# A change to a kernel

A Trainium2 kernel in Tile for eight cores. Each change is traced through the code before it is run; then its result is given, and at the end why.

## The inputs

From the reference program:

~~~python
kernel_name = 'mk_adaln_d1_jaxref_r4_1923bd'
~~~

The reference program's inputs, by name, type and shape, before any split over the cores:

~~~text
L0_attn_x: bfloat16 [2, 2048, 256]
L0_attn_Wq: bfloat16 [2, 128, 256]
L0_attn_Wk: bfloat16 [128, 256]
L0_attn_Wv: bfloat16 [128, 256]
L0_attn_Wo: bfloat16 [256, 256]
L0_ffn_Wg: bfloat16 [256, 8]
L0_ffn_bg: bfloat16 [8]
L0_ffn_Wt: bfloat16 [256, 1]
L0_ffn_bt: bfloat16 [1]
L0_ffn_W1: bfloat16 [8, 256, 1024]
L0_ffn_b1: bfloat16 [8, 1024]
L0_ffn_W2: bfloat16 [8, 1024, 256]
L0_ffn_b2: bfloat16 [8, 256]
L0_c: bfloat16 [2, 256]
L0_wmod: bfloat16 [256, 1536]
~~~

## The kernel

This version passes the check below.

~~~python
from contextlib import ExitStack
import numpy as np
import ml_dtypes
import concourse.bass as bass
from concourse import mybir
BF = mybir.dt.bfloat16
F32 = mybir.dt.float32
ACT = mybir.ActivationFunctionType
OP = mybir.AluOpType
AX = mybir.AxisListType
PSUM = bass.MemoryType.PSUM
NOSYNC = mybir.DependencyInfo(mybir.DependencyClass.NoSync, mybir.DependencyReason.DATA)
SYNC = mybir.DependencyInfo(mybir.DependencyClass.Sync, mybir.DependencyReason.DATA)
def input_shard_spec():
    return {"L0_attn_x": ("core_a", None, None), "L0_c": ("core_a", None)}
def _tables():
    hs = 128
    i = np.arange(hs // 2)
    theta = 10000.0 ** (-4.0 * i.astype(np.float32) / hs)
    tab = np.zeros((4, 128, 3, 512), np.float32)
    p = np.arange(128)
    for j in range(4):
        t = (512 * np.arange(4)[:, None] + 4 * p[None, :] + j).reshape(-1)
        ang = t[None, :].astype(np.float32) * theta[:, None].astype(np.float32)
        cos, sin = np.cos(ang), np.sin(ang)
        tab[j, 0::2, 0], tab[j, 1::2, 0] = cos, cos
        tab[j, 0::2, 1], tab[j, 1::2, 1] = -sin, sin
        for jp in range(4):
            tab[j, :, 2, jp * 128:(jp + 1) * 128] = (4 * p[:, None] + jp) <= (4 * p[None, :] + j)
    eye = np.eye(128, dtype=np.float32)
    swap = eye.reshape(128, 64, 2)[:, :, ::-1].reshape(128, 128)
    ident = np.concatenate([eye, swap], axis=1)
    bf = ml_dtypes.bfloat16
    return tab.reshape(4, 128, 1536).astype(bf), ident.astype(bf)
def kernel(tc, ins, outs):
    nc = tc.nc
    out = outs[0]
    x = ins["L0_attn_x"]
    tab_np, ident_np = _tables()
    tab_d = nc.inline_tensor(tab_np, name="ropemask")
    ident_d = nc.inline_tensor(ident_np, name="identswap")
    j = nc.sync.partition_id() % 4
    es = ExitStack()
    with es:
        cst = es.enter_context(tc.sbuf_pool(name="cst", bufs=1))
        sm = es.enter_context(tc.sbuf_pool(name="sm", bufs=2))
        ps = es.enter_context(tc.tile_pool(name="ps", bufs=1, space=PSUM))
        def big(name):
            return ps.tile([128, 4, 256], F32, name=name, tag="S", bufs=2)
        def mid(shape, dt, name):
            return ps.tile(shape, dt, name=name, tag="O", bufs=2)
        def misc(shape, dt, name):
            return ps.tile(shape, dt, name=name, tag="misc", bufs=2)
        es.enter_context(tc.manual_schedule())
        b4 = (nc.vector.partition_id() // 4) * 4
        nc.scalar.preload_act_table_set("natural_log_exp_and_others")
        cT = cst.tile([128, 2], BF, name="cT")
        ident = cst.tile([128, 256], BF, name="ident")
        wmod = cst.tile([128, 2, 1536], BF, name="wmod")
        wmv = ins["L0_wmod"].rearrange("(t p) n -> p t n", p=128)
        wq = cst.tile([128, 4, 256], BF, name="wq")
        xt = cst.tile([128, 4, 256], BF, name="xt")
        tab = cst.tile([128, 3, 512], BF, name="tab")
        wo = cst.tile([128, 2, 256], BF, name="wo")
        wgt = cst.tile([128, 2, 9], BF, name="wgt")
        bgt = cst.tile([1, 9], BF, name="bgt")
        b1r = cst.tile([64, 128], BF, name="b1r")
        b2t = cst.tile([8, 256], BF, name="b2t")
        xv = x[0].rearrange("(s p k) d -> p s k d", s=4, p=128, k=4)
        nc.scalar.dma_start(out=ident[:], in_=ident_d[:, :])
        nc.scalar.dma_start(out=wq[:, 2, :], in_=ins["L0_attn_Wk"][:, :])
        nc.scalar.dma_start(out=wq[:, 3, :], in_=ins["L0_attn_Wv"][:, :])
        for a in range(2):
            nc.sync.dma_start(out=xt[:, 2 * a:2 * a + 2, :],
                              in_=xv[:, 2 * a:2 * a + 2, bass.ds(j, 1), :].rearrange("p s k d -> p s (k d)"))
        nc.sync.dma_start(out=wmod[:, :, 0:512], in_=wmv[:, :, 0:512])
        nc.sync.dma_start(out=tab[:], in_=tab_d[bass.ds(j, 1), :, :].rearrange("o p n -> p (o n)"))
        nc.sync.dma_start(out=wmod[:, :, 512:1536], in_=wmv[:, :, 512:1536])
        nc.gpsimd.dma_start(out=cT[:], in_=ins["L0_c"].rearrange("o (t p) -> p (o t)", p=128))
        nc.gpsimd.dma_start(out=wq[:, 0:2, :], in_=ins["L0_attn_Wq"].rearrange("h k d -> k h d"))
        epst = cst.tile([128, 1], F32, name="epst")
        nc.vector.memset(epst[:], 1e-5)
        nhalf = cst.tile([128, 1], F32, name="nhalf")
        nc.gpsimd.memset(nhalf[:], -0.5)
        ones = cst.tile([128, 128], BF, name="ones")
        nc.gpsimd.memset(ones[:], 1.0)
        Vc = cst.tile([128, 4, 4, 130], BF, name="Vc")
        nc.gpsimd.memset(Vc[:, :, :, 128:129], 1.0)
        nc.gpsimd.dma_start(out=wgt[:, :, 0:8], in_=ins["L0_ffn_Wg"].rearrange("(t p) n -> p t n", p=128))
        nc.gpsimd.dma_start(out=wgt[:, :, 8:9], in_=ins["L0_ffn_Wt"].rearrange("(t p) n -> p t n", p=128))
        nc.gpsimd.dma_start(out=bgt[:, 0:8], in_=ins["L0_ffn_bg"].rearrange("(o e) -> o e", o=1))
        nc.gpsimd.dma_start(out=bgt[:, 8:9], in_=ins["L0_ffn_bt"].rearrange("(o e) -> o e", o=1))
        nc.gpsimd.dma_start(out=wo[:], in_=ins["L0_attn_Wo"].rearrange("(t p) n -> p t n", p=128))
        nc.gpsimd.dma_start(out=b1r[:], in_=ins["L0_ffn_b1"].rearrange("e (f p) -> (e f) p", p=128))
        nc.gpsimd.dma_start(out=b2t[:], in_=ins["L0_ffn_b2"][:, :])
        W1 = [cst.tile([128, 2, 1024], BF, name=f"w1_{e}") for e in range(8)]
        W2 = [cst.tile([128, 8, 256], BF, name=f"w2_{e}") for e in range(8)]
        def load_w1(e):
            return nc.sync.dma_start(out=W1[e][:], in_=ins["L0_ffn_W1"][e].rearrange("(t p) f -> p t f", p=128))
        def load_w2(e):
            return nc.sync.dma_start(out=W2[e][:], in_=ins["L0_ffn_W2"][e].rearrange("(t p) d -> p t d", p=128))
        idn = ident[:, 0:128]
        swp = ident[:, 128:256]
        Kc = cst.tile([128, 4, 4, 128], BF, name="Kc")
        qT = cst.tile([128, 4, 2, 128], BF, name="qT")
        kv = [cst.tile([128, 256], BF, name=f"kv{s}") for s in range(4)]
        evr = [cst.tile([128, 8, 256], BF, name=f"evr{s}") for s in range(4)]
        fin = [cst.tile([128, 8, 256], BF, name=f"fin{s}") for s in range(4)]
        res = [cst.tile([128, 256], BF, name=f"res{s}") for s in range(4)]
        x1 = cst.tile([128, 4, 256], F32, name="x1")
        h2T = [cst.tile([128, 2, 256], BF, name=f"h2T{a}") for a in range(2)]
        acc = cst.tile([128, 4, 256], F32, name="acc")
        cc = es.enter_context(tc.collective(
            replica_groups=[list(range(8))],
            shared_outs=[t[:] for t in evr] + [t[:] for t in fin], sems=8))
        ce = sm.tile([128, 2], F32, name="ce")
        nc.scalar.activation(ce[:], cT[:], ACT.Exp, scale=-1.0)
        nc.vector.tensor_scalar_add(ce[:], ce[:], 1.0)
        nc.vector.reciprocal(ce[:], ce[:])
        sc = cst.tile([128, 2], BF, name="sc")
        nc.vector.tensor_mul(sc[:], cT[:], ce[:])
        wT = cst.tile([128, 2, 7, 128], BF, name="wT")
        def transpose_w(ws, lo, dt):
            pw = ps.tile([128, 4, 128], BF, name="pw", tag="S", bufs=2)
            for i, w in enumerate(ws):
                nc.tensor.transpose(pw[:, i, :], wq[:, w if w < 4 else w - 4, dt * 128:(dt + 1) * 128], idn if w < 4 else swp)
            nc.scalar.copy(out=wT[:, dt, lo:lo + len(ws), :], in_=pw[:, 0:len(ws), :])
        for dt in range(2):
            transpose_w((2, 6, 3), 0, dt)
        modc = cst.tile([128, 12], F32, name="modc")
        def mod_cols(cols):
            pm = misc([128, 8], F32, "pm")
            for i, col in enumerate(cols):
                for t in range(2):
                    nc.tensor.matmul(pm[:, i:i + 1], lhsT=wmod[:, t, col:col + 128], rhs=sc[:, t:t + 1],
                                     start=(t == 0), stop=(t == 1))
            return pm
        mv = cst.tile([128, 4, 2], F32, name="mv")
        lv = cst.tile([128, 4], F32, name="lv")
        rstd = cst.tile([128, 4], F32, name="rstd")
        xn = cst.tile([128, 4, 256], BF, name="xn")
        hT = [cst.tile([128, 2, 256], BF, name=f"hT{a}") for a in range(2)]
        def rope_mm(wi, wsi, a, tag="S"):
            pk = ps.tile([128, 2, 256], F32, name="pk", tag=tag, bufs=2)
            for v, w in enumerate((wi, wsi)):
                for dt in range(2):
                    nc.tensor.matmul(pk[:, v, :], lhsT=wT[:, dt, w, :], rhs=hT[a][:, dt, :], start=(dt == 0), stop=(dt == 1))
            return pk
        def rope_mul(pk, a):
            ra = sm.tile([128, 256], BF, name="ra")
            rb = sm.tile([128, 256], BF, name="rb")
            nc.vector.tensor_mul(ra[:], pk[:, 0, :], tab[:, 0, a * 256:(a + 1) * 256])
            nc.vector.tensor_mul(rb[:], pk[:, 1, :], tab[:, 1, a * 256:(a + 1) * 256])
            return ra, rb
        sts = [None] * 4
        def ln_stats(s):
            sts[s] = sm.tile([128, 6], F32, name="st", bufs=4)
            nc.vector.bn_stats(out=sts[s][:], in_=xt[:, s, :])
        def ln_rstd(a):
            for s in (2 * a, 2 * a + 1):
                nc.vector.bn_aggr(out=mv[:, s, :], in_=sts[s][:])
            sl = slice(2 * a, 2 * a + 2)
            nc.scalar.activation(lv[:, sl], mv[:, sl, 1], ACT.Ln, bias=epst[:])
            nc.scalar.activation(rstd[:, sl], lv[:, sl], ACT.Exp, scale=-0.5)
        def ln_apply(a):
            for s in (2 * a, 2 * a + 1):
                nc.vector.tensor_scalar(out=xn[:, s, :], in0=xt[:, s, :], scalar1=mv[:, s, 0:1],
                                        scalar2=rstd[:, s:s + 1], op0=OP.subtract, op1=OP.mult)
        def h_transpose(a):
            pt = mid([128, 2, 256], BF, "pt")
            for i in range(2):
                for dt in range(2):
                    nc.tensor.transpose(pt[:, dt, i * 128:(i + 1) * 128], xn[:, 2 * a + i, dt * 128:(dt + 1) * 128], idn)
            return pt
        def h_evac(a, pt):
            nc.scalar.activation(hT[a][:, 0, :], pt[:, 0, :], ACT.Identity, bias=modc[:, 0:1], scale=modc[:, 2:3])
            nc.vector.tensor_scalar(out=hT[a][:, 1, :], in0=pt[:, 1, :], scalar1=modc[:, 3:4], scalar2=modc[:, 1:2],
                                    op0=OP.mult, op1=OP.add)
        def v_mm(a):
            pv = misc([128, 2, 128], F32, "pv")
            for i in range(2):
                for dt in range(2):
                    nc.tensor.matmul(pv[:, i, :], lhsT=hT[a][:, dt, i * 128:(i + 1) * 128], rhs=wT[:, dt, 2, :],
                                     start=(dt == 0), stop=(dt == 1))
            return pv
        triggers = []
        def send_kv(a, pk, pv):
            for i in range(2):
                nc.scalar.copy(out=kv[2 * a + i][:, 128:256], in_=pv[:, i, :])
            ra, rb = rope_mul(pk, a)
            for i in range(2):
                s = 2 * a + i
                nc.vector.tensor_add(kv[s][:, 0:128], ra[:, i * 128:(i + 1) * 128], rb[:, i * 128:(i + 1) * 128])
                inc = cc.remote_dma_broadcast_einops(evr[s][:], kv[s][:], remote_sem=cc.sems[s], repeat="R p f -> S p R f")
                triggers.append(cc.last_trigger)
                cc.wait_inc(cc.sems[s], inc, acquire=[evr[s][:]])
        def q_rope(a, h, pq):
            ra, rb = rope_mul(pq, a)
            nc.vector.tensor_add(qT[:, 2 * a:2 * a + 2, h, :], ra[:].rearrange("p (s t) -> p s t", s=2),
                                 rb[:].rearrange("p (s t) -> p s t", s=2))
        gt = cst.tile([128, 4], F32, name="gt")
        gu = cst.tile([128, 4], F32, name="gu")
        gc = cst.tile([128, 4], F32, name="gc")
        wog = cst.tile([128, 2, 256], BF, name="wog")
        dg = cst.tile([128, 2, 128], BF, name="dg")
        woT = cst.tile([128, 2, 256], BF, name="woT")
        gbb = cst.tile([128, 256], BF, name="gbb")
        b1T = cst.tile([128, 64], F32, name="b1T")
        b2g = cst.tile([8, 256], BF, name="b2g")
        ln_stats(0)
        ln_stats(1)
        ln_rstd(0)
        for dt in range(2):
            transpose_w((0, 1, 4, 5), 3, dt)
        ln_apply(0)
        pm = mod_cols((0, 128, 256, 384))
        pt = h_transpose(0)
        ln_stats(2)
        nc.vector.tensor_copy(modc[:, 0:2], pm[:, 0:2])
        nc.vector.tensor_scalar_add(modc[:, 2:4], pm[:, 2:4], 1.0)
        h_evac(0, pt)
        ln_stats(3)
        ln_rstd(1)
        pk = rope_mm(0, 1, 0)
        pv = v_mm(0)
        send_kv(0, pk, pv)
        pq = rope_mm(3, 5, 0)
        pm = mod_cols((768, 896, 1024, 1152, 512, 640, 1280, 1408))
        pb1 = misc([128, 64], BF, "pb1")
        nc.tensor.transpose(pb1[:], b1r[:], ident[0:64, 0:64])
        ln_apply(1)
        pt = h_transpose(1)
        q_rope(0, 0, pq)
        h_evac(1, pt)
        pk = rope_mm(0, 1, 1)
        nc.scalar.copy(out=b1T[:], in_=pb1[:])
        nc.vector.tensor_copy(gc[:], pm[:, 4:8])
        nc.vector.tensor_copy(modc[:, 4:6], pm[:, 0:2])
        nc.vector.tensor_scalar_min(gu[:], gc[:], -0.25)
        nc.vector.tensor_scalar_add(modc[:, 6:8], pm[:, 2:4], 1.0)
        nc.vector.scalar_tensor_tensor(out=gt[:], in0=gc[:], scalar=0.25, in1=gu[:], op0=OP.max, op1=OP.subtract)
        nc.vector.scalar_tensor_tensor(out=gt[:], in0=gc[:], scalar=0.0, in1=gt[:], op0=OP.is_ge, op1=OP.mult)
        nc.vector.tensor_add(gc[:], gt[:], gu[:])
        for t in range(2):
            nc.scalar.mul(wog[:, t, :], wo[:, t, :], gc[:, t:t + 1])
        pv = v_mm(1)
        send_kv(1, pk, pv)
        for t in range(2):
            nc.scalar.mul(dg[:, t, :], idn, gc[:, 2 + t:3 + t])
        pq = rope_mm(4, 6, 0)
        q_rope(0, 1, pq)
        pq = [rope_mm(3, 5, 1, "O"), rope_mm(4, 6, 1, "O")]
        po = misc([128, 2, 256], BF, "po")
        for h in range(2):
            for t in range(2):
                nc.tensor.transpose(po[:, h, t * 128:(t + 1) * 128], wog[:, t, h * 128:(h + 1) * 128], idn)
        nc.scalar.copy(out=woT[:], in_=po[:])
        pg = misc([128, 256], F32, "pg")
        for t in range(2):
            nc.tensor.matmul(pg[:, t * 128:(t + 1) * 128], lhsT=ones[:], rhs=dg[:, t, :], start=True, stop=True)
        nc.scalar.copy(out=gbb[:], in_=pg[:])
        for e in range(8):
            for d in (load_w1(e), load_w2(e)):
                tc.add_manual_dep(d.ins, triggers[-1].ins.name, SYNC, reason="weights behind kv exchange")
        def copy_kv(s):
            src = evr[s][:, bass.ds(b4, 4), :]
            nc.vector.tensor_copy(Kc[:, s], src[:, :, 0:128])
            nc.vector.tensor_copy(Vc[:, s, :, 0:128], src[:, :, 128:256])
        mk = tab[:, 2, :].rearrange("p (a t) -> p a t", a=4)
        def scores(s, g):
            pS = big("pS")
            for jp in range(4):
                nc.tensor.matmul(pS[:, jp, :], lhsT=Kc[:, g, jp, :], rhs=qT[:, s].rearrange("p h t -> p (h t)"),
                                 start=True, stop=True)
            P = sm.tile([128, 4, 2, 128], BF, name="P", bufs=4)
            nc.scalar.activation(P[:].rearrange("p a h t -> p a (h t)"), pS[:], ACT.Exp, scale=float(128 ** -0.5))
            return P
        def mask(s, g, P):
            if g == s:
                for h in range(2):
                    nc.vector.tensor_mul(P[:, :, h, :], P[:, :, h, :], mk)
        def values(s, g, pO, P):
            for h in range(2):
                for jp in range(4):
                    nc.tensor.matmul(pO[:, h, 0:129], lhsT=P[:, jp, h, :], rhs=Vc[:, g, jp, 0:129],
                                     start=(g == 0 and jp == 0 and h == 0), stop=(g == s and jp == 3),
                                     skip_group_check=True)
        def post(s, pO):
            On = sm.tile([128, 2, 128], BF, name="On")
            rl = sm.tile([128, 2], F32, name="rl")
            nc.vector.reciprocal(rl[:], pO[:, :, 128])
            nc.vector.tensor_mul(On[:], pO[:, :, 0:128], rl[:].unsqueeze(2).to_broadcast([128, 2, 128]))
            yield
            yield
            pOT = misc([128, 256], BF, "pOT")
            for h in range(2):
                nc.tensor.transpose(pOT[:, h * 128:(h + 1) * 128], On[:, h, :], idn)
            OT = sm.tile([128, 256], BF, name="OT")
            nc.vector.tensor_copy(OT[:], pOT[:])
            yield
            py = misc([128, 256], F32, "py")
            for h in range(2):
                nc.tensor.matmul(py[:], lhsT=OT[:, h * 128:(h + 1) * 128], rhs=woT[:, h, :], start=(h == 0), stop=(h == 1))
            nc.vector.tensor_add(x1[:, s, :], py[:], xt[:, s, :])
            st = sm.tile([128, 6], F32, name="st", bufs=4)
            m2 = sm.tile([128, 2], F32, name="m2")
            rs2 = sm.tile([128, 1], F32, name="rs2")
            nc.vector.bn_stats(out=st[:], in_=x1[:, s, :])
            nc.vector.bn_aggr(out=m2[:], in_=st[:])
            nc.gpsimd.tensor_scalar_add(rs2[:], m2[:, 1:2], 1e-5)
            nc.gpsimd.tensor_tensor(rs2[:], rs2[:], nhalf[:, 0:1], op=OP.pow)
            yield
            yield
            xn2 = sm.tile([128, 256], BF, name="xn2")
            nc.vector.tensor_scalar(out=xn2[:], in0=x1[:, s, :], scalar1=m2[:, 0:1], scalar2=rs2[:],
                                    op0=OP.subtract, op1=OP.mult)
            yield
            ph = misc([128, 256], BF, "ph")
            for t in range(2):
                nc.tensor.transpose(ph[:, t * 128:(t + 1) * 128], xn2[:, t * 128:(t + 1) * 128], idn)
            hs = slice((s % 2) * 128, (s % 2 + 1) * 128)
            nc.scalar.activation(h2T[s // 2][:, 0, hs], ph[:, 0:128], ACT.Identity, bias=modc[:, 4:5], scale=modc[:, 6:7])
            nc.vector.tensor_scalar(out=h2T[s // 2][:, 1, hs], in0=ph[:, 128:256], scalar1=modc[:, 7:8], scalar2=modc[:, 5:6],
                                    op0=OP.mult, op1=OP.add)
        ww = cst.tile([128, 4, 8], F32, name="ww")
        def router(a):
            pl = misc([128, 2, 16], F32, "pl")
            for i in range(2):
                for t in range(2):
                    nc.tensor.matmul(pl[:, i, 0:9], lhsT=h2T[a][:, t, i * 128:(i + 1) * 128], rhs=wgt[:, t, :],
                                     start=(t == 0), stop=False)
                nc.tensor.matmul(pl[:, i, 0:9], lhsT=ones[0:1, :], rhs=bgt[:], start=False, stop=True)
            lg = sm.tile([128, 2, 9], F32, name="lg")
            mx = sm.tile([128, 2], F32, name="mx")
            nc.vector.tensor_reduce(out=mx[:], in_=pl[:, :, 0:8], axis=AX.X, op=OP.max)
            nc.vector.tensor_copy(lg[:, :, 8:9], pl[:, :, 8:9])
            nc.vector.tensor_tensor(lg[:, :, 0:8], pl[:, :, 0:8], mx[:].unsqueeze(2).to_broadcast([128, 2, 8]), op=OP.subtract)
            th = sm.tile([128, 2, 9], F32, name="th")
            nc.scalar.activation(th[:], lg[:], ACT.Tanh, scale=0.5)
            yield
            w = ww[:, 2 * a:2 * a + 2, :]
            ex = sm.tile([128, 2, 8], F32, name="ex")
            ssum = sm.tile([128, 2], F32, name="ssum")
            thr = sm.tile([128, 2], F32, name="thr")
            nc.vector.tensor_scalar(out=ex[:], in0=th[:, :, 0:8], scalar1=-1.0, scalar2=1.0, op0=OP.mult, op1=OP.add)
            nc.vector.tensor_scalar(out=thr[:], in0=th[:, :, 8], scalar1=0.0625, scalar2=0.0625, op0=OP.mult, op1=OP.add)
            nc.vector.reciprocal(ex[:], ex[:])
            nc.vector.scalar_tensor_tensor(out=ex[:], in0=th[:, :, 0:8], scalar=1.0, in1=ex[:], op0=OP.add, op1=OP.mult)
            nc.vector.tensor_reduce(out=ssum[:], in_=ex[:], axis=AX.X, op=OP.add)
            nc.vector.tensor_mul(thr[:], thr[:], ssum[:])
            nc.vector.tensor_sub(w, ex[:], thr[:].unsqueeze(2).to_broadcast([128, 2, 8]))
            nc.vector.tensor_scalar_max(w, w, 0.0)
            wsum = sm.tile([128, 2], F32, name="wsum")
            nc.vector.tensor_reduce(out=wsum[:], in_=w, axis=AX.X, op=OP.add)
            nc.vector.scalar_tensor_tensor(out=wsum[:], in0=wsum[:], scalar=0.0, in1=wsum[:], op0=OP.is_equal, op1=OP.add)
            nc.vector.reciprocal(wsum[:], wsum[:])
            nc.vector.tensor_mul(w, w, wsum[:].unsqueeze(2).to_broadcast([128, 2, 8]))
            wwb = sm.tile([128, 2, 8], BF, name="wwb")
            nc.vector.tensor_copy(wwb[:], w)
            yield
            yield
            wwT = sm.tile([8, 256], BF, name="wwT")
            pwt = misc([8, 256], BF, "pwt")
            for i in range(2):
                nc.tensor.transpose(pwt[:, i * 128:(i + 1) * 128], wwb[:, i, :], idn)
            nc.vector.tensor_copy(wwT[:], pwt[:])
            yield
            for i in range(2):
                s = 2 * a + i
                pb = misc([128, 256], F32, "pb")
                nc.tensor.matmul(pb[:], lhsT=wwT[:, i * 128:(i + 1) * 128], rhs=b2g[:], start=True, stop=True)
                nc.vector.tensor_add(acc[:, s, :], pb[:], x1[:, s, :])
        active = []
        def step():
            for g in list(active):
                try:
                    next(g)
                except StopIteration:
                    active.remove(g)
        H1 = {}
        def layer1_chunk(a, e, q):
            if q == 0:
                H1[a, e] = sm.tile([128, 8, 256], BF, name="h1", bufs=3)
            h1 = H1[a, e]
            p1 = big("p1")
            for f4 in range(4):
                f = q * 4 + f4
                for t in range(2):
                    nc.tensor.matmul(p1[:, f4, :], lhsT=W1[e][:, t, f * 128:(f + 1) * 128], rhs=h2T[a][:, t, :],
                                     start=(t == 0), stop=(t == 1))
            for f4 in range(4):
                f = q * 4 + f4
                nc.scalar.activation(h1[:, f, :], p1[:, f4, :], ACT.Gelu_apprx_tanh,
                                     bias=b1T[:, e * 8 + f:e * 8 + f + 1])
            step()
        def layer1(a, e):
            for q in range(2):
                layer1_chunk(a, e, q)
        def layer2(a, e):
            for i in range(2):
                s = 2 * a + i
                p2 = mid([128, 256], F32, "p2")
                for f in range(8):
                    nc.tensor.matmul(p2[:], lhsT=H1[a, e][:, f, i * 128:(i + 1) * 128], rhs=W2[e][:, f, :],
                                     start=(f == 0), stop=(f == 7))
                dst = acc[:, s, :] if e < 7 else res[s][:]
                nc.vector.scalar_tensor_tensor(out=dst, in0=p2[:], scalar=ww[:, s, e:e + 1], in1=acc[:, s, :],
                                               op0=OP.mult, op1=OP.add)
                if e == 7:
                    inc = cc.remote_dma_broadcast_einops(fin[s][:], res[s][:], remote_sem=cc.sems[4 + s],
                                                         repeat="R p f -> S p R f")
                    cc.wait_inc(cc.sems[4 + s], inc, acquire=[fin[s][:]])
                    nc.sync.dma_start(
                        out=out[:, s * 512:(s + 1) * 512, :].rearrange("b (p k) d -> p b (k d)", k=4),
                        in_=fin[s][:].rearrange("p (b k) d -> p b (k d)", b=2))
        def scale_w2(e):
            nc.vector.tensor_mul(W2[e][:], W2[e][:], gbb[:].unsqueeze(1).to_broadcast([128, 8, 256]))
        units = [(s, g) for s in range(4) for g in range(s + 1)]
        copy_kv(0)
        pOs = {}
        Pt = {0: scores(*units[0])}
        copy_kv(1)
        Pt[1] = scores(*units[1])
        for h in range(2):
            q_rope(1, h, pq[h])
        for u, (s, g) in enumerate(units):
            if u in (1, 2):
                copy_kv(u + 1)
            mask(s, g, Pt[u])
            if u + 2 < len(units):
                Pt[u + 2] = scores(*units[u + 2])
            step()
            if u == 9:
                layer1_chunk(0, 0, 0)
            if g == 0:
                pOs[s] = mid([128, 2, 256], F32, "pO")
            values(s, g, pOs[s], Pt.pop(u))
            if g == s:
                active.append(post(s, pOs[s]))
                next(active[-1])
            if u == 3:
                nc.vector.tensor_mul(b2g[:], b2t[:], gbb[0:8, :])
        seq = [(a, e) for a in range(2) for e in range(8)]
        active.append(router(0))
        layer1_chunk(0, 0, 1)
        scale_w2(0)
        for n in range(1, 18):
            if n < 16:
                layer1(*seq[n])
            if n == 2:
                step()
            if n == 4:
                active.append(router(1))
            if n >= 2:
                layer2(*seq[n - 2])
            if n < 8:
                scale_w2(n)
~~~

## The check

Each version is built for the chip and then run in the instruction-level simulator with its race detector on. The run must end, and the outputs must be finite and agree with the reference within bounds. A version can fail by a data race, a semaphore race, a deadlock, NaN or inf, wrong values, a read of memory that it has not written, or a refusal by the build. The simulator fills memory that was never written with NaN and refuses most reads of bytes that still belong to an earlier tile. Tile gives a tile its slot at its first write; tiles of one tag take their slots in the order in which the code first writes them, while other ready work may be reordered; a deadlock over slots is found when the kernel is built. The race detector takes semaphore waits and drains, with what follows from them, as order. Queue order serves between TensorE's matmuls and transposes, except in the row-tile case below; on another engine it does not order a compute instruction's write after an earlier compute instruction's read, whatever the distance. It also counts as data races, when nothing orders them, two engines on one PSUM bank and 32-partition quadrant, reads included; two matmuls from different row tiles of one tiling mode into one bank and quadrant; and two Pool instructions in which different Q7 cores both read or both write the same 16 partitions, the cores being counted from each operand's start partition. A wait on an engine's compute instruction covers its earlier compute instructions. Most reads of SBUF or PSUM bytes last written under another tensor's name are refused, padding included.

## Change 1, to the kernel above

~~~diff
--- before.py
+++ after.py
@@ -231,7 +231,9 @@
         ln_apply(1)
         pt = h_transpose(1)
         q_rope(0, 0, pq)
+        pq = rope_mm(4, 6, 0)
         h_evac(1, pt)
+        q_rope(0, 1, pq)
         pk = rope_mm(0, 1, 1)
         nc.scalar.copy(out=b1T[:], in_=pb1[:])
         nc.vector.tensor_copy(gc[:], pm[:, 4:8])
@@ -247,18 +249,17 @@
         send_kv(1, pk, pv)
         for t in range(2):
             nc.scalar.mul(dg[:, t, :], idn, gc[:, 2 + t:3 + t])
-        pq = rope_mm(4, 6, 0)
-        q_rope(0, 1, pq)
-        pq = [rope_mm(3, 5, 1, "O"), rope_mm(4, 6, 1, "O")]
         po = misc([128, 2, 256], BF, "po")
         for h in range(2):
             for t in range(2):
                 nc.tensor.transpose(po[:, h, t * 128:(t + 1) * 128], wog[:, t, h * 128:(h + 1) * 128], idn)
         nc.scalar.copy(out=woT[:], in_=po[:])
+        pq = [rope_mm(3, 5, 1, "O")]
         pg = misc([128, 256], F32, "pg")
         for t in range(2):
             nc.tensor.matmul(pg[:, t * 128:(t + 1) * 128], lhsT=ones[:], rhs=dg[:, t, :], start=True, stop=True)
         nc.scalar.copy(out=gbb[:], in_=pg[:])
+        pq.append(rope_mm(4, 6, 1, "O"))
         for e in range(8):
             for d in (load_w1(e), load_w2(e)):
                 tc.add_manual_dep(d.ins, triggers[-1].ins.name, SYNC, reason="weights behind kv exchange")
@@ -323,6 +324,7 @@
             nc.vector.tensor_scalar(out=h2T[s // 2][:, 1, hs], in0=ph[:, 128:256], scalar1=modc[:, 7:8], scalar2=modc[:, 5:6],
                                     op0=OP.mult, op1=OP.add)
         ww = cst.tile([128, 4, 8], F32, name="ww")
+        wwb = [cst.tile([128, 2, 8], BF, name=f"wwb{a}") for a in range(2)]
         def router(a):
             pl = misc([128, 2, 16], F32, "pl")
             for i in range(2):
@@ -355,21 +357,19 @@
             nc.vector.scalar_tensor_tensor(out=wsum[:], in0=wsum[:], scalar=0.0, in1=wsum[:], op0=OP.is_equal, op1=OP.add)
             nc.vector.reciprocal(wsum[:], wsum[:])
             nc.vector.tensor_mul(w, w, wsum[:].unsqueeze(2).to_broadcast([128, 2, 8]))
-            wwb = sm.tile([128, 2, 8], BF, name="wwb")
-            nc.vector.tensor_copy(wwb[:], w)
-            yield
-            yield
+            nc.vector.tensor_copy(wwb[a][:], w)
+        def b2_term(a):
             wwT = sm.tile([8, 256], BF, name="wwT")
             pwt = misc([8, 256], BF, "pwt")
             for i in range(2):
-                nc.tensor.transpose(pwt[:, i * 128:(i + 1) * 128], wwb[:, i, :], idn)
+                nc.tensor.transpose(pwt[:, i * 128:(i + 1) * 128], wwb[a][:, i, :], idn)
             nc.vector.tensor_copy(wwT[:], pwt[:])
             yield
             for i in range(2):
                 s = 2 * a + i
                 pb = misc([128, 256], F32, "pb")
                 nc.tensor.matmul(pb[:], lhsT=wwT[:, i * 128:(i + 1) * 128], rhs=b2g[:], start=True, stop=True)
-                nc.vector.tensor_add(acc[:, s, :], pb[:], x1[:, s, :])
+                nc.vector.tensor_add(acc[:, s, :], pb[:], acc[:, s, :])
         active = []
         def step():
             for g in list(active):
@@ -404,7 +404,8 @@
                     nc.tensor.matmul(p2[:], lhsT=H1[a, e][:, f, i * 128:(i + 1) * 128], rhs=W2[e][:, f, :],
                                      start=(f == 0), stop=(f == 7))
                 dst = acc[:, s, :] if e < 7 else res[s][:]
-                nc.vector.scalar_tensor_tensor(out=dst, in0=p2[:], scalar=ww[:, s, e:e + 1], in1=acc[:, s, :],
+                nc.vector.scalar_tensor_tensor(out=dst, in0=p2[:], scalar=ww[:, s, e:e + 1],
+                                               in1=acc[:, s, :] if e else x1[:, s, :],
                                                op0=OP.mult, op1=OP.add)
                 if e == 7:
                     inc = cc.remote_dma_broadcast_einops(fin[s][:], res[s][:], remote_sem=cc.sems[4 + s],
@@ -426,32 +427,35 @@
         for u, (s, g) in enumerate(units):
             if u in (1, 2):
                 copy_kv(u + 1)
-            mask(s, g, Pt[u])
+            if u == 8:
+                mask(*units[9], Pt[9])
+            elif u < 8:
+                mask(s, g, Pt[u])
             if u + 2 < len(units):
                 Pt[u + 2] = scores(*units[u + 2])
             step()
-            if u == 9:
-                layer1_chunk(0, 0, 0)
             if g == 0:
                 pOs[s] = mid([128, 2, 256], F32, "pO")
             values(s, g, pOs[s], Pt.pop(u))
             if g == s:
+                if u == 9:
+                    active.append(router(0))
+                    next(active[-1])
                 active.append(post(s, pOs[s]))
                 next(active[-1])
             if u == 3:
                 nc.vector.tensor_mul(b2g[:], b2t[:], gbb[0:8, :])
         seq = [(a, e) for a in range(2) for e in range(8)]
-        active.append(router(0))
+        layer1_chunk(0, 0, 0)
         layer1_chunk(0, 0, 1)
         scale_w2(0)
-        for n in range(1, 18):
+        for n in range(1, 17):
             if n < 16:
                 layer1(*seq[n])
-            if n == 2:
-                step()
             if n == 4:
                 active.append(router(1))
-            if n >= 2:
-                layer2(*seq[n - 2])
+            layer2(*seq[n - 1])
+            if seq[n - 1][1] == 0:
+                active.append(b2_term(seq[n - 1][0]))
             if n < 8:
                 scale_w2(n)
~~~

### Trace

1. Inventory, in diff order.
   - Hunk 1: `rope_mm(4, 6, 0)` and `q_rope(0, 1, pq)` move ahead of `pk = rope_mm(0, 1, 1)`. Touches tag S, tags ra/rb and qT[:, 0:2, 1].
   - Hunk 2: the two `"O"` rope products now go after `po` and after `pg`. Touches tags O and misc.
   - Hunk 3: `wwb` becomes two named cst tiles, 32 bytes per partition each.
   - Hunk 4: router loses its tail to `b2_term(a)`, which adds `pb` to acc instead of to x1. Touches tag misc, wwT, acc.
   - Hunk 5: layer2 at e = 0 takes `x1[:, s, :]` as in1.
   - Hunk 6: the mask of unit 9 moves to u = 8; router(0) starts at u = 9; chunk (0,0,0) follows the loop; layer2 lags by one; range becomes 1..16.

2. Hunk 1, slots of S (two). The first-write order is pw four times, pk(0), pq(3,5,0), pq(4,6,0), pk(1), then the pS tiles. pq(4,6,0) takes pk(0)'s slot, whose readers are the two `tensor_mul` of `send_kv(0, pk, pv)`, emitted earlier. pk(1) takes pq(3,5,0)'s slot, read by `q_rope(0, 0, pq)`, also earlier. pS(0) takes pq(4,6,0)'s slot, read by the moved `q_rope(0, 1, pq)`. Each slot wait points back in program order, so no cycle arises here.

3. Hunk 1, data. Does the product have its operands? `transpose_w((0, 1, 4, 5), 3, dt)` fills wT indices 3..6, and hT[0] came from `h_evac(0, pt)`; both precede. The name `pq` is consumed by `q_rope(0, 1, pq)` before `pq = [rope_mm(3, 5, 1, "O")]` rebinds it. `pk` and `pv` for send_kv(1) are still the a = 1 values. ra and rb have two buffers, and each pair is consumed by its own add before a third pair is written.

4. Hunk 2. Tag O order is pt(0), pt(1), pq[0], pq[1], pO(0). pq[0] needs pt(0)'s readers, pq[1] needs `h_evac(1, pt)`; both are earlier. pO(0) is first written at u = 0, after `for h in range(2): q_rope(1, h, pq[h])`, which frees both slots. The list has two entries by then, because `pq.append(...)` precedes that loop. misc order stays pm, pb1, pv, po, pg. pg needs pv(1) read, which send_kv(1) does first, so the new interleaving on TensorE waits on nothing later.

5. Hunk 3. Space: the growth is tens of bytes, and the large tiles sum to roughly 176 KiB against about 208 KiB usable, so room remains. `wwb` inside router and b2_term is now the outer list, and each use indexes `wwb[a]`; no local assignment shadows it.

6. Does router(0) at u = 9 read an h2T[0] half not yet written? units are (0,0),(1,0),(1,1),(2,0),(2,1),(2,2),(3,0)..(3,3). post has six yields: one `next` at creation, then six steps to finish.
   - post(0): created at u = 0, steps u = 1..6.
   - post(1): created at u = 2, steps u = 3..8; the last writes `h2T[0]` columns 128:256.
   - router(0): first `next` at u = 9, after that unit's `step()`.
   Both halves are written. Tile's tracked dependencies on the named h2T tile carry the wait to the matmul.

7. The remaining steps.
   - post(2): created at u = 5, steps u = 6..9 take it to its fifth yield. active is [post2, router0, post3] after u = 9.
   - Chunk (0,0,0): post2 writes xn2; router0 computes ww[:, 0:2] and wwb[0] and ends; post3 passes its second yield.
   - Chunk (0,0,1): post2 writes h2T[1] columns 0:128 and ends; post3 does pOT.
   - n = 1: post3 does py and x1[:, 3], then an empty segment.
   - n = 2: post3 writes xn2, then h2T[1] columns 128:256.
   layer1(1,0) comes at n = 8, so h2T[1] is complete. router(1) is appended at n = 4 after that layer1, then runs its two segments in n = 5, again after h2T[1].

8. Is ww ready for the earlier layer2? layer2(0,0) runs at n = 1, and ww[:, 0:2] was issued in chunk (0,0,0). layer2(1,0) is at n = 9, ww[:, 2:4] at n = 5. x1 for s = 0..3 is written by n = 1. Both reads meet written bytes.

9. Is acc read before written? layer2(a,0) has `in1=acc[:, s, :] if e else x1[:, s, :]` with dst acc, so the first acc write reads x1 only. b2_term(0) is appended after it at n = 1; at n = 2 the first chunk does pwt and wwT, the second adds `pb` to acc. layer2(0,1) at the end of n = 2 then reads the updated acc. For a = 1: layer2(1,0) at n = 9, the term inside n = 10, layer2(1,1) at its end. Each path counts x1 once and b2 once. b2g was written at u = 3. The `e == 7` store into res therefore includes the b2 term.

10. Trip counts. n = 1..16 calls layer2 on seq[0]..seq[15], each once. At n = 16 no layer1 runs, and layer2(1,7) closes. h1 has three buffers; at most two are live. scale_w2(n) is issued at the end of trip n and layer2 of expert n at trip n+1; scale_w2(0) precedes the loop. W2[e] is hence scaled before its first matmul, by a tracked dependency on W2[e].

11. Masks. Units 0, 2 and 5 are masked in `elif u < 8`. At u = 8, `mask(*units[9], Pt[9])` uses the P made at u = 7 through `Pt[u + 2]`. Unit 8 is (3,2), which needs none, and u = 9 applies no second mask. `values` at u = 9 comes after. P has four buffers against at most three live.

12. misc and bank conflicts. Every tile among pOT, py, ph, pl, pwt and pb is written and read out inside one generator segment, so no misc slot stays held across a yield. The Trainium skill's PSUM page treats two engines on one bank and quadrant as an error; each of these tiles occupies its own padded bank, and successors in a slot wait for the release. pl sits between pO's last matmul and post(3)'s reads but uses another bank than pO.

13. Operand legality. The new in1 x1 is fp32 SBUF with in0 p2 as the sole PSUM tensor, within the skill's limit of one PSUM tensor input for VectorE. `tensor_add(acc, pb, acc)` is likewise one PSUM and one SBUF input, elementwise in place. Collective sends keep their order: s = 0..3 for kv, then s = 0,1 at n = 8 and s = 2,3 at n = 16, with the same semaphores and acquires. Router(0)'s Tanh now falls between Exp and Gelu; the skill says the compiler back end places the table loads.

14. Weighing. No fault was found. The riskiest new access is router(0)'s read of h2T[0] at u = 9, closed by post(1)'s last segment in the `step()` of u = 8. Next is the late b2 addition to acc, closed by `in1=acc[:, s, :] if e else x1[:, s, :]` with b2_term appended after it. The forecast is that the version passes.

Verdict before the run: it passes the check (chance of passing: 90 in 100).

### Result

The version passed the check.

## Why change 1 passed

A near version read memory that it had not written, or went out of bounds:

~~~text
concourse.bass_interp.WorkerFailure: Worker process crashed during simulation: 1 (exit code 1), 2 (exit code 1), 3 (exit code 1), 4 (exit code 1), 5 (exit code 1), 6 (exit code 1), 7 (exit code 1), 8 (exit code 1)
Worker 1 raised RuntimeError: Attempt to read data for sbuf tensor acc_183 (id: 58) accessed memory that's uninitialized
(The other workers' errors are in this exception's `raised`, and on stderr.)
~~~

From that version to this one:

~~~diff
--- before.py
+++ after.py
@@ -325,4 +325,5 @@
                                     op0=OP.mult, op1=OP.add)
         ww = cst.tile([128, 4, 8], F32, name="ww")
+        wwb = [cst.tile([128, 2, 8], BF, name=f"wwb{a}") for a in range(2)]
         def router(a):
             pl = misc([128, 2, 16], F32, "pl")
@@ -357,12 +358,10 @@
             nc.vector.reciprocal(wsum[:], wsum[:])
             nc.vector.tensor_mul(w, w, wsum[:].unsqueeze(2).to_broadcast([128, 2, 8]))
-            wwb = sm.tile([128, 2, 8], BF, name="wwb")
-            nc.vector.tensor_copy(wwb[:], w)
-            for _ in range(3):
-                yield
+            nc.vector.tensor_copy(wwb[a][:], w)
+        def b2_term(a):
             wwT = sm.tile([8, 256], BF, name="wwT")
             pwt = misc([8, 256], BF, "pwt")
             for i in range(2):
-                nc.tensor.transpose(pwt[:, i * 128:(i + 1) * 128], wwb[:, i, :], idn)
+                nc.tensor.transpose(pwt[:, i * 128:(i + 1) * 128], wwb[a][:, i, :], idn)
             nc.vector.tensor_copy(wwT[:], pwt[:])
             yield
@@ -457,4 +456,6 @@
                 active.append(router(1))
             layer2(*seq[n - 1])
+            if seq[n - 1][1] == 0:
+                active.append(b2_term(seq[n - 1][0]))
             if n < 8:
                 scale_w2(n)
~~~

The weakest place is `nc.vector.tensor_add(acc[:, s, :], pb[:], acc[:, s, :])`, which reads acc and so needs an earlier write to those bytes. That write is `layer2(a, 0)`, whose in1 is x1 and whose dst is acc. This version appends `b2_term` only after it, under `if seq[n - 1][1] == 0:`. For a = 1, layer2 writes acc[:, 2:4] at n = 9 and the term adds in the second chunk of n = 10.

The near version kept the term inside `router`, behind `for _ in range(3): yield`. Its lines outside the differing hunks equal those printed here.
- Half 0 survives: the add comes in the first chunk of n = 2, after layer2's write at n = 1.
- Half 1 does not: `router(1)` is appended at n = 4, does its two segments in n = 5, passes yields two and three in n = 6, transposes in the first chunk of n = 7 and adds in the second. That is before n = 9.

The message, `acc_183` "uninitialized", fits this read; it names the tensor, not the columns, and by the count above only half 1's add precedes its write. The rule, from the check and the message: for most reads of SBUF or PSUM, this one of acc included, the bytes must be written under the tensor's own name before they are read. The kernel before the change wrote acc from `pb[:], x1[:, s, :]`, so acc was not read there.

The trace in hindsight. Step 9 decided it: it placed layer2(1,0) at n = 9 and the b2 addition inside n = 10, and the same for half 0 at n = 1 and n = 2. No step that the forecast rests on is false; only step 5's growth of tens of bytes is wrong, since the two cst tiles of wwb replace the two buffers of the same size that its tag had in sm. The result settles for the simulator the doubts closed by count: the early `router(0)` at u = 9 (step 6), x1 and ww before layer2 (step 8), the new interleaving of the O and misc products, whose slot order within each tag is unchanged (step 4). Step 5 gave an approximate space total, and the build accepted it. Step 13 left the placement of the Tanh table load to the compiler back end; on a chip that is not run.

To carry over. When an accumulator's initial write moves to another routine and a later term becomes an in-place add, count for each half the trip of the first write and the trip of the add, since a fixed number of yields may suit one half and not the other.
